# A change to a kernel

A Trainium2 kernel in raw Bass. Each change is traced through the code before it is run; then its result is given, and at the end why.

## The inputs

From the reference program:

~~~python
kernel_name = 'mk_prb_d1_jaxref_r8_63418c'
_drawn_inputs = setup_inputs
def setup_inputs(seed: int=0):
    np.random.seed(seed)
    _w = jnp.asarray
    def _L0_attn_setup():
        import jax, jax.numpy as jnp
        import numpy as np
        import math
        D_MODEL = 128
        NUM_HEADS = 16
        THETA = 10000.0
        def _rope(x, theta):
            n, d_k = (x.shape[-2], x.shape[-1])
            powers = jnp.arange(0, d_k, 2, dtype=jnp.float32) / d_k
            freqs = 1.0 / theta ** powers
            t = jnp.arange(n, dtype=jnp.float32)
            angles = jnp.outer(t, freqs)
            cos = jnp.cos(angles).astype(x.dtype)
            sin = jnp.sin(angles).astype(x.dtype)
            x_even = x[..., 0::2]
            x_odd = x[..., 1::2]
            rot_even = x_even * cos - x_odd * sin
            rot_odd = x_even * sin + x_odd * cos
            return jnp.stack([rot_even, rot_odd], axis=-1).reshape(x.shape)
        key = jax.random.key(seed)
        ks = jax.random.split(key, 5)
        B, N, D = (2, 256, D_MODEL)
        std = math.sqrt(2.0 / (D + D))
        x = jax.random.normal(ks[0], (B, N, D), dtype=jnp.float32)
        wq = jax.random.normal(ks[1], (D, D), dtype=jnp.float32) * std
        wk = jax.random.normal(ks[2], (D, D), dtype=jnp.float32) * std
        wv = jax.random.normal(ks[3], (D, D), dtype=jnp.float32) * std
        wo = jax.random.normal(ks[4], (D, D), dtype=jnp.float32) * std
        return {'x': x, 'wq': wq, 'wk': wk, 'wv': wv, 'wo': wo}
    _L0_attn_in = _L0_attn_setup()
    def _L0_ffn_setup():
        import jax, jax.numpy as jnp
        import numpy as np
        B, S, K, N = (8, 1024, 128, 128)
        key = jax.random.key(seed)
        k1, k2, k3, k4 = jax.random.split(key, 4)
        x = jax.random.normal(k1, (B, S, K), dtype=jnp.float32)
        CB = jnp.clip(jnp.round(jax.random.normal(k2, (N, K), dtype=jnp.float32) * 42.0), -127.0, 127.0)
        SCB = jax.random.uniform(k3, (N,), dtype=jnp.float32, minval=0.5, maxval=2.0)
        bias = jax.random.normal(k4, (N,), dtype=jnp.float32) * 0.02
        return {'x': x, 'CB': CB, 'SCB': SCB, 'bias': bias}
    _L0_ffn_in = _L0_ffn_setup()
    _d = {'L0_attn_x': _L0_attn_in['x'], 'L0_attn_wq': _L0_attn_in['wq'], 'L0_attn_wk': _L0_attn_in['wk'], 'L0_attn_wv': _L0_attn_in['wv'], 'L0_attn_wo': _L0_attn_in['wo'], 'L0_ffn_CB': _L0_ffn_in['CB'], 'L0_ffn_SCB': _L0_ffn_in['SCB'], 'L0_ffn_bias': _L0_ffn_in['bias']}
    _x0 = _d['L0_attn_x']
    _d['L0_attn_x'] = jax.random.normal(jax.random.fold_in(jax.random.key(seed), 1), (2, 1024, 128), dtype=_x0.dtype)
    del _x0
    return _d
def setup_inputs(seed=0):
    import zlib
    import numpy as np
    out = dict(_drawn_inputs(seed))
    spreads = {}
    factors = {'L0_attn_wq': 2.761, 'L0_attn_wk': 2.711, 'L0_ffn_bias': 8.0}
    for name, (base, spread) in spreads.items():
        noise = np.random.default_rng([zlib.crc32(name.encode()), seed]).standard_normal(out[name].shape)
        drawn = base * np.exp(spread * noise) if base else spread * noise
        out[name] = jnp.asarray(drawn.astype(out[name].dtype))
    for name, factor in factors.items():
        out[name] = (out[name] * factor).astype(out[name].dtype)
    return out
~~~

## The kernel

This version passes the check below. Parts that the changes do not touch are left out, as marked.

~~~python
from contextlib import ExitStack
import numpy as np
import concourse.bass as bass
from concourse import mybir
P = 128
BATCH, SEQ, DM = 2, 1024, 128
HEADS, DH = 16, 8
TILES = BATCH * SEQ // P
TPB = SEQ // P
HALF = 512
QUAD = 4
QUADS = BATCH * HEADS // QUAD
SLOTS = 3
PARTS = 3
GROUP = PARTS * DH
STACK = PARTS * GROUP
SHIFT = STACK
NSHIFT = 2
SCALE = float(1.0 / np.sqrt(np.float32(DH)))
EPS = 1e-5
LOWEST = -3.0e38
TWO_MINUS_ONES = float(np.frombuffer(np.array([0xBF80BF80], np.uint32).tobytes(), np.float32)[0])
F32 = mybir.dt.float32
BF16 = mybir.dt.bfloat16
ALU = mybir.AluOpType
ACT = mybir.ActivationFunctionType
FULL, D0, D1, D2 = range(4)
STEPS = [(D0, 0, 0), (D1, 0, None), (D2, 0, None)]
STEPS += [(FULL, 1, kb) for kb in range(4)]
STEPS += [(D0, 1, 4), (D1, 1, None), (D2, 1, None)]
NSTEPS = len(STEPS)
BANKS = [2 if kind == D2 else 4 for kind, _, _ in STEPS]
BANK_END = [sum(BANKS[:s + 1]) for s in range(NSTEPS)]
NBANKS = sum(BANKS)
MASKS = [{FULL: 0, D0: 1, D1: 2, D2: 1}[kind] for kind, _, _ in STEPS]
MASK_END = [sum(MASKS[:s + 1]) for s in range(NSTEPS)]
NMASKS = sum(MASKS)
LAST = {0: 2, 1: 9}
FIRST = {0: 0, 1: 3}
LAG = 2
B_RING = 3
STRIP = 32
P_RING = 5
UNITS = []
# ... lines 45 to 47 left out
NUNITS = len(UNITS)
HALF_UNITS = sum(t < TPB // 2 for t, _ in UNITS)
AHEAD = None
UNIT_BANK = [
# ... lines 52 to 60 left out
TURN_BANK = [
# ... lines 62 to 70 left out
VALUE_BANK = [
# ... lines 72 to 80 left out
SAVE_BANK = [
# ... lines 82 to 90 left out
SPLIT_MASKS = [[0, 0], [4, 9], [13, 13], [20, 24], [28, 29], [36, 40], [44, 45], [52, 56]]
def place(i, bank):
    return -1 if bank is AHEAD else NBANKS * i + bank
UNIT_AT = [[place(i - 1, b) for b in UNIT_BANK[i]] for i in range(QUADS)]
TURN_AT = [[place(i - 1, b) for b in TURN_BANK[i]] for i in range(QUADS)]
VALUE_AT = [[place(i, b) for b in VALUE_BANK[i]] for i in range(QUADS)]
SAVE_AT = [[place(i, b) for b in SAVE_BANK[i]] for i in range(QUADS)]
RING_TURNS = sorted(n for row in TURN_AT for n in row if n >= 0)
def ring_place(i, n):
    return NBANKS * i + n + sum(m < NBANKS * i + n for m in RING_TURNS)
def turn_place(i, hf):
    at = TURN_AT[i][hf]
    return at + 1 + RING_TURNS.index(at)
def unit_place(u, j):
    t, heads = UNITS[u]
    w = (t + 1) * P
    pitch = HALF if len(heads) == 2 else 256 if t == 1 else w
    return (j - heads[0]) * pitch, w
GROUPS = TILES // 2
EARLY = {250: 0, 261: 1, 270: 2, 279: 3}
TURN_BACK, PROJECT = 4, 6
TASKS = [("late", 4), ("late", 5), ("v", 0), ("v", 1), ("ffn", 0), ("ffn", 1), ("late", 6), ("max", 0), ("late", 7),
         ("max", 1)]
FIRST_TASKS = 3
TASK_AFTER = {0: (3, 0), 1: (3, 1), 3: (4, 0), 4: (4, 1), 5: (5, 0), 6: (5, 1), 8: (6, 0), 9: (6, 1), 11: (7, 0), 12: (8, 0),
              13: (8, 1)}
LATE = 4
def attention_ffn_kernel(nc, x, weights, rope, scb, bias, out):
    ctx = ExitStack()
    with ctx:
        def sb(name, shape, dt):
            return ctx.enter_context(nc.sbuf_tensor(name, shape, dt))
        def sem(name):
            return ctx.enter_context(nc.semaphore(name))
# ... lines 125 to 127 left out
        w_sb = sb("w_sb", [P, 7, DM], F32)
        rope_sb = sb("rope_sb", [P, 2, SEQ], F32)
        scb_sb = sb("scb_sb", [P, DM], F32)
        bias_sb = sb("bias_sb", [P, DM], F32)
# ... lines 132 to 137 left out
        cmask = sb("cmask", [P, SEQ], F32)
# ... lines 139 to 142 left out
        va = sb("va", [P, TPB, QUAD, 32], F32)
        qs = sb("qs", [P, SLOTS, 2, QUAD, HALF], BF16)
        ks = sb("ks", [P, SLOTS, 2, QUAD, HALF], BF16)
# ... lines 146 to 153 left out
        parts = ot[:, QUADS // 2:, :].rearrange("p a b -> p (a b)").bitcast(BF16)\
            .rearrange("p (r n t) -> p r n t", r=2, t=HALF)
        def part(c, n):
            return parts[:, (c // 2) % 2, PARTS * (c % 2) + n, :]
        masked_scores = prod[:, :, :, :].rearrange("p u m q -> p u (m q)")
        y_sb = xn
        psA = ctx.enter_context(nc.psum_tensor("psA", [P, 4 * HALF], F32))
        psB = ctx.enter_context(nc.psum_tensor("psB", [P, B_RING * HALF], F32))
        psV = ctx.enter_context(nc.psum_tensor("psV", [P, HALF], F32))
        scratch = (nc.dram_tensor("q_scratch", [HEADS, PARTS + 2, DH, BATCH * SEQ], BF16),
                   nc.dram_tensor("k_scratch", [HEADS, PARTS, DH, BATCH * SEQ], BF16))
        def bank_a(n):
            return psA[:, n * HALF:(n + 1) * HALF]
        def bank_b(n):
            return psB[:, n * HALF:(n + 1) * HALF]
        def round_bank(r, w):
            if r % 2:
                return bank_a(w)
            return bank_b(w) if w < 3 else psV[:, :]
        def task_bank(n, m):
            return round_bank(0, 2 * (n % 2) + m)
        def turn_bank(g):
            return bank_a(g) if g < 2 else task_bank(1, g - 2)
        def raw(c, m):
            if c < LATE + 2:
                at = 8 * (c % 2) + 4 * m
                return xn[:, at:at + 4, :].rearrange("p t d -> p (t d)")
            at = (2 * (c % 2) + m) * HALF
            return xnT[:, at:at + HALF]
        ffn_sb = ot[:, 2:4, :]
        def result_bank(g, n):
            if g < GROUPS - 2:
                return bank_a(n)
            late = g - (GROUPS - 2)
            return bank_a(2 * late + n) if n < 2 else round_bank(0, 2 * late + n - 2)
        x_in = [sem(f"x_in{g}") for g in range(4)]
        w_in = sem("w_in")
        w_late_in = sem("w_late_in")
        rope_in = [sem(f"rope_in{h}") for h in range(2)]
        vec_in = sem("vec_in")
        ident_ready = sem("ident_ready")
        cmask_ready = sem("cmask_ready")
        pads_ready = sem("pads_ready")
        wq_scaled = sem("wq_scaled")
        cb_scaled = sem("cb_scaled")
        ln_step = sem("ln_step")
        rstd_step = sem("rstd_step")
        rstd_ready = sem("rstd_ready")
        xn_ready = sem("xn_ready")
        xn_turned = sem("xn_turned")
        xnT_ready = sem("xnT_ready")
        projected = sem("projected")
        products = sem("products")
        rotated = sem("rotated")
        part1 = sem("part1")
# ... lines 209 to 211 left out
        scratch_out = [sem(f"scratch_out{r}") for r in range(4)]
# ... lines 213 to 237 left out
        y_ready = sem("y_ready")
        y_out = sem("y_out")
        def wait(eng, semaphore, value):
            if value > 0:
                eng.wait_ge(semaphore, value)
        def stack_loaded(i):
            return 16 * (2 * PARTS * (i // SLOTS + 1) + i // SLOTS)
        SHIFT_DMAS = 2
        ROUND_DMAS = 2 * PARTS + 2
        block = ctx.enter_context(nc.Block())
        @block.sync
        def _(sp):
            xv = x.rearrange("(t p) d -> p t d", p=P)
            for g in range(4):
                sp.dma_start(x_sb[:, 4 * g:4 * g + 4, :], xv[:, 4 * g:4 * g + 4, :]).then_inc(x_in[g], 16)
            for half in range(2):
                cols = slice(half * HALF, (half + 1) * HALF)
                sp.dma_start(rope_sb[:, :, cols], rope[:, :, cols]).then_inc(rope_in[half], 16)
            def store_part(c, n):
                tok = c // 2 * HALF
                sp.wait_ge((part1, part2, part3)[n], c + 1)
                for m in (n, PARTS + n) if c % 2 == 0 and n < 2 else (n,):
                    sp.dma_start(scratch[c % 2][:, m, :, tok:tok + HALF], part(c, n)).then_inc(scratch_out[c // 2], 16)
            def store_parts(r):
                for n in range(PARTS):
                    for c in (2 * r, 2 * r + 1):
                        store_part(c, n)
            def load_stack(i, hf):
                slot, heads, tok = i % SLOTS, slice((i % 4) * QUAD, (i % 4 + 1) * QUAD), (i // 4) * SEQ + hf * HALF
                ready = stack_in[slot][hf]
                for g in range(PARTS):
                    for source, first, stack in ((scratch[0], g, qs), (scratch[1], 0, ks)):
                        sp.dma_start(stack[g * GROUP:(g + 1) * GROUP, slot, hf, :, :],
                                     source[heads, first:first + PARTS, :, tok:tok + HALF]
                                     .rearrange("h p d t -> (p d) h t")).then_inc(ready, 16)
                if i >= SLOTS:
                    sp.dma_start(qs[SHIFT:SHIFT + NSHIFT, slot, hf, :, :],
                                 qs[SHIFT + NSHIFT:SHIFT + 2 * NSHIFT, slot, hf, :, :]).then_inc(ready, 16)
            def store_shifts(i, hf):
                slot = i % SLOTS
                sp.wait_ge(shift_split, 2 * i + hf + 1)
                for r in range(NSHIFT):
                    sp.dma_start(qs[SHIFT + r:SHIFT + r + 1, slot, hf, :, :].rearrange("r h (t q) -> r (h t) q", q=P),
                                 shiftsT[:, hf, r, :]).then_inc(shift_in[hf], 16)
            store_parts(0)
            sp.wait_ge(pads0_ready, 2)
            sp.wait_ge(scratch_out[0], 16 * ROUND_DMAS)
            load_stack(0, 0)
            store_parts(1)
            sp.wait_ge(scratch_out[1], 16 * ROUND_DMAS)
            load_stack(0, 1)
            sp.wait_ge(pads_ready, 4)
            load_stack(1, 0)
            load_stack(1, 1)
# ... lines 292 to 296 left out
            for i in range(1, QUADS):
# ... lines 298 to 301 left out
                if i + 2 < QUADS:
                    if i == 2:
                        for r in range(2, 4):
                            sp.wait_ge(scratch_out[r], 16 * ROUND_DMAS)
                    sp.wait_ge(b_filled, ring_place(i, 0))
                    load_stack(i + 2, 0)
                    load_stack(i + 2, 1)
            ov = out.rearrange("(t p) d -> p t d", p=P)
            for g in range(GROUPS):
                sp.wait_ge(y_ready, g + 1)
                sp.dma_start(ov[:, 2 * g:2 * g + 2, :], y_sb[:, 2 * g:2 * g + 2, :]).then_inc(y_out, 16)
            sp.wait_ge(y_out, 16 * GROUPS)
        @block.gpsimd
        def _(pool):
            pool.memset(ident[:, :], 0.0).then_inc(ident_ready, 1)
            pool.wait_ge(ident_ready, 1)
            pool.affine_select(out=ident[:, :], in_=ident[:, :], compare_op=ALU.not_equal, fill=1.0, base=0,
                               pattern=[[-1, P]], channel_multiplier=1).then_inc(ident_ready, 1)
            pool.memset(exponent[:, :], -0.5).then_inc(rstd_step, 1)
            def pads(stack, slot, value, ready):
                pool.memset(stack[:, slot, :, :, :].rearrange("p a h t -> p (a h t)").bitcast(F32), value)\
                    .then_inc(ready, 1)
            pads(qs, 0, 0.0, pads0_ready)
            pads(qs, 1, 0.0, pads_ready)
            for g in range(4):
                bt = slice(4 * g, 4 * g + 4)
                pool.wait_ge(ln_step, 2 * g + 2)
                pool.tensor_scalar(var_eps[:, bt], mv[:, bt, 1], EPS, None, ALU.add).then_inc(rstd_step, 1)
                pool.wait_ge(rstd_step, g + 2)
                pool.tensor_tensor(rstd[:, bt], var_eps[:, bt], exponent[:, bt], ALU.pow).then_inc(rstd_ready, 1)
            pool.memset(cmask[:, :], 0.0).then_inc(cmask_ready, 1)
            pool.wait_ge(cmask_ready, 1)
            pool.affine_select(out=cmask[:, SEQ - P:SEQ], in_=cmask[:, SEQ - P:SEQ],
                               compare_op=ALU.is_ge, fill=LOWEST, base=0, pattern=[[-1, P]],
                               channel_multiplier=1).then_inc(cmask_ready, 1)
            pads(ks, 1, TWO_MINUS_ONES, pads_ready)
            def third_part(c):
                pool.wait_ge(part2, c + 1)
                if c >= LATE:
                    pool.wait_ge(scratch_out[c // 2 - 2], 16 * ROUND_DMAS)
                left = rest[:, c % 2, :] if c < LATE else raw(c, 1)
                pool.tensor_tensor(part(c, 2), left, part(c, 1), ALU.subtract).then_inc(part3, 1)
            def rotate(c, m):
                n, cols = c - LATE, slice((c // 2 % 2) * HALF, (c // 2 % 2 + 1) * HALF)
                if m < 2:
                    pool.wait_ge(task_saved, TASKS.index(("late", c)) + 1)
                    pool.tensor_tensor(raw(c, m), raw(c, m), rope_sb[:, m, cols], ALU.mult).then_inc(late_step, 1)
                else:
                    pool.wait_ge(late_step, 2 * n + 2)
                    pool.tensor_tensor(raw(c, 0), raw(c, 0), raw(c, 1), ALU.add).then_inc(late_rotated, 1)
            def leave(c):
                pool.wait_ge(part1, c + 1)
                pool.tensor_tensor(raw(c, 1), raw(c, 0), part(c, 0), ALU.subtract).then_inc(late_rest, 1)
            third_part(0)
            third_part(1)
            third_part(2)
            third_part(3)
            pads(qs, 2, 0.0, pads_ready)
            pads(ks, 2, TWO_MINUS_ONES, pads_ready)
            for half in range(2):
                pool.wait_ge(rope_in[half], 16)
            def split_maxima(i, hf):
                n = 2 * i + hf
                high, low = shiftsT[:, hf, 0, :], shiftsT[:, hf, 1, :]
                if i == 0:
                    pool.wait_ge(task_saved, TASKS.index(("max", hf)) + 1)
                else:
                    pool.wait_ge(exp_done, turn_place(i, hf) + 1)
                wait(pool, shift_in[hf], i * (16 * SHIFT_DMAS))
                pool.tensor_copy(high, maxT[:, hf, :]).then_inc(split_step, 1)
                pool.wait_ge(split_step, n + 1)
                pool.tensor_tensor(low, maxT[:, hf, :], high, ALU.subtract).then_inc(shift_split, 1)
            def copy_v(i, hf):
                tiles, ch = (i // 4) * TPB + hf * 4, (i % 4) * (QUAD * DH)
                src = v_all[:, tiles:tiles + 4, ch:ch + QUAD * DH].rearrange("p t (h d) -> p t h d", d=DH)
                pool.tensor_copy(va[:, hf * 4:hf * 4 + 4, :, 0:DH], src).then_inc(va_ready, 1)
            def mask(i, s, m):
                kind = STEPS[s][0]
                buf = ring[:, s % P_RING, :]
                if m == 0:
                    pool.wait_ge(exp_done, ring_place(i, BANK_END[s] - 1) + 1)
                if kind == D2:
                    view = buf[:, 0:QUAD * 256].rearrange("p (h q) -> p h q", h=QUAD)[:, :, 0:P]
                else:
                    view = buf.rearrange("p (h k q) -> p h k q", h=QUAD, k=4)[:, :, 3 * m, :]
                pool.affine_select(out=view, in_=view, compare_op=ALU.is_ge, fill=0.0, base=0,
                                   pattern=[[0, QUAD], [1, P]], channel_multiplier=-1).then_inc(masked, 1)
            def add_bias(n):
                tiles = slice(4 * n, 4 * n + 4)
                pool.wait_ge(xb_ready, 4)
                pool.tensor_tensor(x_sb[:, tiles, :], x_sb[:, tiles, :],
                                   bias_sb[:, :].unsqueeze(1).to_broadcast([P, 4, DM]), ALU.add).then_inc(xb_ready, 1)
            def add_ffn(n):
                if n == 0:
                    pool.wait_ge(xn_ready, TILES)
                    pool.wait_ge(task_saved, TASKS.index(("ffn", 1)) + 1)
                tiles = slice(4 * n, 4 * n + 4)
                pool.tensor_tensor(x_sb[:, tiles, :].rearrange("p t d -> p (t d)"),
                                   x_sb[:, tiles, :].rearrange("p t d -> p (t d)"),
                                   ffn_sb[:, n // 2, (n % 2) * HALF:(n % 2 + 1) * HALF], ALU.add).then_inc(xb_ready, 1)
            pool.wait_ge(vec_in, 32)
            pool.wait_ge(w_late_in, 16)
            pool.tensor_scalar(scb_sb[:, :], scb_sb[:, :], 1.0 / 127.0, None, ALU.mult).then_inc(cb_scaled, 1)
            pool.memset(va[:, :, :, :], 0.0).then_inc(cb_scaled, 1)
            pool.wait_ge(cb_scaled, 2)
            pool.tensor_tensor(w_sb[:, 6, :], w_sb[:, 6, :], scb_sb[:, :], ALU.mult).then_inc(cb_scaled, 1)
            pool.memset(va[:, :, :, DH:DH + 1], 1.0).then_inc(cb_scaled, 1)
            def rotate_all(c):
                for m in range(3):
                    rotate(c, m)
            rotate_all(4)
            rotate_all(5)
            split_maxima(0, 0)
# ... lines 415 to 421 left out
            def splits(done):
                for i in range(1, QUADS):
                    for hf in range(2):
                        if SPLIT_MASKS[i][hf] == done:
                            split_maxima(i, hf)
            def steps(i, which):
                done = i * NMASKS + MASK_END[which[0]] - MASKS[which[0]]
                for s in which:
                    for m in range(MASKS[s]):
                        mask(i, s, m)
                        done += 1
                        splits(done)
            for i in range(QUADS):
                wait(pool, pv_done, i * NSTEPS - 3)
                if i == 0:
                    pool.wait_ge(task_saved, TASKS.index(("v", 1)) + 1)
                copy_v(i, 0)
                steps(i, (0,))
# ... lines 440 to 455 left out
                    third_part(6)
                    third_part(7)
                steps(i, (8, 9))
        @block.scalar
        def _(act):
            act.dma_start(w_sb[:, 0:4, :], weights[:, 0:4, :]).then_inc(w_in, 16)
            act.wait_ge(x_in[3], 16)
            act.dma_start(w_sb[:, 4:7, :], weights[:, 4:7, :]).then_inc(w_late_in, 16)
            act.dma_start(scb_sb[:, :], scb.partition_broadcast(P)).then_inc(vec_in, 16)
            act.dma_start(bias_sb[:, :], bias.partition_broadcast(P)).then_inc(vec_in, 16)
            act.wait_ge(w_in, 16)
            act.activation(w_sb[:, 0:2, :], w_sb[:, 0:2, :], ACT.Copy, scale=SCALE).then_inc(wq_scaled, 1)
            def turned_rows(g):
                act.wait_ge(xn_turned, g + 1)
                act.activation(xnT[:, g * HALF:(g + 1) * HALF], turn_bank(g), ACT.Copy).then_inc(xnT_ready, 1)
            def parts_of(c, n):
                if c < LATE:
                    act.wait_ge((rotated, rest1)[n], c + 1)
                    source = (rot, rest)[n][:, c % 2, :]
                else:
                    act.wait_ge((late_rotated, late_rest)[n], c - LATE + 1)
                    act.wait_ge(scratch_out[c // 2 - 2], 16 * ROUND_DMAS)
                    source = raw(c, n)
                act.activation(part(c, n), source, ACT.Copy).then_inc((part1, part2)[n], 1)
            def save_task(n):
                kind, c = TASKS[n]
                act.wait_ge(task_filled, n + 1)
                if kind == "max":
                    act.activation(maxT[:, c, :], task_bank(n, 0)[0:16, 0:P], ACT.Copy).then_inc(task_saved, 1)
                    return
                for m in range(2):
                    if kind == "late":
                        dst = raw(c, m)
                    elif kind == "v":
                        dst = v_all[:, 8 * c + 4 * m:8 * c + 4 * m + 4, :].rearrange("p t d -> p (t d)")
                    else:
                        dst = ffn_sb[:, c, m * HALF:(m + 1) * HALF]
                    last = act.activation(dst, task_bank(n, m), ACT.Copy)
                last.then_inc(task_saved, 1)
            turned_rows(0)
            turned_rows(1)
            for r in range(LATE // 2):
                for n in range(2):
                    parts_of(2 * r, n)
                    parts_of(2 * r + 1, n)
                if r == 0:
                    turned_rows(2)
                    turned_rows(3)
            for n in range(len(TASKS) - 1):
                save_task(n)
            for n in range(2):
                parts_of(4, n)
                parts_of(5, n)
            save_task(len(TASKS) - 1)
            def save_maxima(i, hf):
                e = turn_place(i, hf)
                act.wait_ge(b_filled, e + 1)
                act.wait_ge(shift_split, 2 * i + hf - 1)
                act.activation(maxT[:, hf, :], bank_b(e % B_RING)[0:16, 0:P], ACT.Copy).then_inc(exp_done, 1)
            def exps(i, s, then=None):
                wait(act, pv_done, i * NSTEPS + s - P_RING + 1)
                for n in range(BANK_END[s] - BANKS[s], BANK_END[s]):
                    k = n - (BANK_END[s] - BANKS[s])
                    e = ring_place(i, n)
                    act.wait_ge(b_filled, e + 1)
                    act.activation(ring[:, s % P_RING, k * HALF:(k + 1) * HALF], bank_b(e % B_RING), ACT.Exp)\
                        .then_inc(exp_done, 1)
                    if then:
                        then(n)
            def save(i, hf):
                act.wait_ge(pv_done, i * NSTEPS + LAST[hf] + 1)
                act.activation(ot[:, i, hf * HALF:(hf + 1) * HALF], psV[:, :], ACT.Copy).then_inc(ot_saved, 1)
            PARTS_AFTER = {(0, 0): (6, 0), (0, 1): (7, 0), (0, 4): (6, 1), (0, 5): (7, 1)}
            def copy_turned(g):
                act.wait_ge(on_turned, g + 1)
                if g >= 2:
                    act.wait_ge(y_filled, g - 1)
                act.activation(onT[:, g % 2, :], result_bank(g, 2)[:, 0:2 * P], ACT.Copy).then_inc(onT_ready, 1)
# ... lines 534 to 554 left out
        def _(dve):
            def statistics(g):
                dve.wait_ge(x_in[g], 16)
                for t in range(4 * g, 4 * g + 4):
                    last = dve.bn_stats(stats[:, t, :], x_sb[:, t, :])
                last.then_inc(ln_step, 1)
                dve.wait_ge(ln_step, 2 * g + 1)
                for t in range(4 * g, 4 * g + 4):
                    last = dve.bn_aggr(mv[:, t, :], stats[:, t, :])
                last.then_inc(ln_step, 1)
            def normalise(g):
                dve.wait_ge(rstd_ready, g + 1)
                for t in range(4 * g, 4 * g + 4):
                    dve.tensor_scalar(xn[:, t, :], x_sb[:, t, :], mv[:, t, 0:1], rstd[:, t:t + 1],
                                      ALU.subtract, ALU.mult).then_inc(xn_ready, 1)
            dve.memset(ks[:, 0, :, :, :].rearrange("p a h t -> p (a h t)").bitcast(F32), TWO_MINUS_ONES)\
                .then_inc(pads0_ready, 1)
            statistics(0)
            statistics(1)
            normalise(0)
            statistics(2)
            normalise(1)
            statistics(3)
            normalise(2)
            normalise(3)
            def leave(c):
                dve.wait_ge(part1, c + 1)
                if c >= 2:
                    dve.wait_ge(part3, c - 1)
                dve.tensor_tensor(rest[:, c % 2, :], rot[:, c % 2, :], part(c, 0),
                                  ALU.subtract).then_inc(rest1, 1)
            for c in range(LATE):
                r, w = divmod(c, 2)
                dve.wait_ge(rope_in[r], 16)
                cols = slice((r % 2) * HALF, (r % 2 + 1) * HALF)
                dve.wait_ge(projected, c + 1)
                for m in range(2):
                    dve.tensor_tensor(prod[:, c % 2, m, :], round_bank(r, 2 * w + m), rope_sb[:, m, cols],
                                      ALU.mult).then_inc(products, 1)
                dve.wait_ge(products, 2 * c + 2)
                dve.tensor_tensor(rot[:, c % 2, :], prod[:, c % 2, 0, :], prod[:, c % 2, 1, :],
                                  ALU.add).then_inc(rotated, 1)
                if c % 2:
                    leave(c - 1)
                    leave(c)
            def maximum(i, u):
                t, heads = UNITS[u]
                dve.wait_ge(a_filled, i * NUNITS + u + 1)
                for j in heads:
                    at, w = unit_place(u, j)
                    col = j * 4 + t % 4
                    last = dve.tensor_tensor_reduce(masked_scores[:, u % 2, at:at + w],
                                                    psA[:, (u % 2) * SEQ + at:(u % 2) * SEQ + at + w],
                                                    cmask[:, SEQ - w:SEQ], 1.0, LOWEST, ALU.add, ALU.max,
                                                    mx[:, i % 2, t // 4, col:col + 1])
                last.then_inc(a_drained, 1)
            dve.wait_ge(cmask_ready, 2)
            for i in range(QUADS):
                for u in range(NUNITS):
                    maximum(i, u)
            dve.wait_ge(part3, 8)
            def normalise_heads(g):
                dve.wait_ge(o_turned, g + 1)
                both = psA[:, 0:SEQ] if g < GROUPS - 1 else psA[:, SEQ:2 * SEQ]
                heads = both.rearrange("p (h c) -> p h c", c=32)
                if g >= 2:
                    dve.wait_ge(on_turned, g - 1)
                dve.reciprocal(rden[:, g % 2, :], heads[:, :, DH]).then_inc(recip_ready, 1)
                dve.wait_ge(recip_ready, g + 1)
                dve.tensor_tensor(on[:, g % 2, :].rearrange("p (h d) -> p h d", d=DH), heads[:, :, 0:DH],
                                  rden[:, g % 2, :].unsqueeze(2).to_broadcast([P, 2 * HEADS, DH]),
                                  ALU.mult).then_inc(on_ready, 1)
            def result(g):
                dve.wait_ge(y_filled, g + 1)
                dve.tensor_tensor(y_sb[:, 2 * g:2 * g + 2, :].rearrange("p t d -> p (t d)"),
                                  result_bank(g, 3)[:, 0:2 * P],
                                  x_sb[:, 2 * g:2 * g + 2, :].rearrange("p t d -> p (t d)"),
                                  ALU.add).then_inc(y_ready, 1)
            for g in range(GROUPS - 2):
                normalise_heads(g)
                if g == 0:
                    dve.wait_ge(xb_ready, 8)
                result(g)
            normalise_heads(GROUPS - 2)
# ... lines 639 to 642 left out
        def _(pe):
            pe.wait_ge(ident_ready, 2)
            def turn_rows(g):
                for t in range(4 * g, 4 * g + 4):
                    pe.wait_ge(xn_ready, t + 1)
                    mm = pe.transpose(turn_bank(g)[:, (t % 4) * P:(t % 4 + 1) * P], xn[:, t, :], ident[:, :])
                mm.then_inc(xn_turned, 1)
            def project_round(r):
                pe.wait_ge(xnT_ready, r + 1)
                for w in range(4):
                    mm = pe.matmul(round_bank(r, w), w_sb[:, w, :], xnT[:, r * HALF:(r + 1) * HALF],
                                   start=True, stop=True)
                    if w % 2:
                        mm.then_inc(projected, 1)
            turn_rows(0)
            turn_rows(1)
            pe.wait_ge(wq_scaled, 1)
            project_round(0)
            project_round(1)
            pe.wait_ge(products, 4)
            turn_rows(2)
            turn_rows(3)
            def task(n, m):
                kind, c = TASKS[n]
                if m == 0:
                    pe.wait_ge(xnT_ready, 4 if n else 3)
                    if n >= 2:
                        pe.wait_ge(task_saved, n - 1)
                    if kind == "v":
                        pe.wait_ge(w_late_in, 16)
                    if kind == "ffn":
                        pe.wait_ge(cb_scaled, 4)
                if kind == "max":
                    turn_maxima(0, c, task_bank(n, 0)).then_inc(task_filled, 1)
                    return
                if kind == "late":
                    mm = pe.matmul(task_bank(n, m), w_sb[:, 2 * (c % 2) + m, :],
                                   xnT[:, (c // 2) * HALF:(c // 2 + 1) * HALF], start=True, stop=True)
                else:
                    for t in range(4):
                        at = (TPB * c + 4 * m + t) * P
                        mm = pe.matmul(task_bank(n, m)[:, t * P:(t + 1) * P], xnT[:, at:at + P],
                                       w_sb[:, 4 if kind == "v" else 6, :], start=True, stop=True)
                if m == 1:
                    mm.then_inc(task_filled, 1)
            def stack(tensor, i, j, start, size):
                half, at = divmod(start, HALF)
                return tensor[:, i % SLOTS, half, j, at:at + size]
            def score_tile(psum, at, size, keys, queries):
                for strip in range(0, P, STRIP):
                    mm = pe.matmul(psum[strip:strip + STRIP, at:at + size], keys[:, strip:strip + STRIP], queries,
                                   start=True, stop=True)
                return mm
            def scores(i, u):
                t, heads = UNITS[u]
                if u in (0, HALF_UNITS):
                    pe.wait_ge(stack_in[i % SLOTS][u // HALF_UNITS], stack_loaded(i))
                wait(pe, a_drained, i * NUNITS + u - 1)
                for j in heads:
# ... lines 702 to 706 left out
            def turn_maxima(i, hf, to):
                pe.wait_ge(a_drained, i * NUNITS + (NUNITS if hf else HALF_UNITS))
                return pe.matmul(to[0:16, 0:P], mx[:, i % 2, hf, :], ident[:, :], start=True, stop=True)
            def turn_in_ring(i, hf):
                e = turn_place(i, hf)
                wait(pe, exp_done, e - B_RING + 1)
                turn_maxima(i, hf, bank_b(e % B_RING)).then_inc(b_filled, 1)
# ... lines 714 to 731 left out
            def values(i, s):
                kind, hf, kb = STEPS[s]
                if kind == FULL:
                    pe.wait_ge(exp_done, ring_place(i, BANK_END[s] - 1) + 1)
                else:
                    pe.wait_ge(masked, i * NMASKS + MASK_END[s])
                if s == FIRST[hf]:
                    wait(pe, ot_saved, 2 * i + hf)
                if s == 0 or s == 7:
                    pe.wait_ge(va_ready, 2 * i + (s == 7) + 1)
                if kind in (FULL, D0):
                    pieces = [(kb, 0, HALF, 0)]
                elif kind == D1:
                    pieces = [(4 * hf + 1, P, HALF, 0), (4 * hf + 3, 3 * P, HALF, 3 * P)]
                else:
                    pieces = [(4 * hf + 2, 2 * P, 256, 0)]
                for b, q0, pitch, at in pieces:
                    for j in range(QUAD):
                        src = ring[:, s % P_RING, j * pitch + at:j * pitch + at + HALF - q0]
                        mm = pe.matmul(psV[32 * j:32 * j + 32, q0:HALF], va[:, b, j, :], src,
                                       start=(s == FIRST[hf]), stop=(s == LAST[hf]))
                mm.then_inc(pv_done, 1)
# ... lines 754 to 760 left out
                        if TURN_AT[i][hf] == n:
                            turn_in_ring(i, hf)
                for i in range(QUADS):
                    for s in range(NSTEPS):
                        if VALUE_AT[i][s] == n:
                            values(i, s)
            for n in range(FIRST_TASKS):
                for m in range(2):
                    task(n, m)
            pe.wait_ge(products, 8)
            for i in range(2):
                for u in range(NUNITS):
                    if UNIT_AT[i][u] < 0:
                        scores(i, u)
                        if i == 0 and u in TASK_AFTER:
                            task(*TASK_AFTER[u])
            task(len(TASKS) - 1, 0)
            pe.wait_ge(task_saved, len(TASKS))
            pe.wait_ge(cb_scaled, 4)
            def turn_tile(to, tile, moving):
                for strip in range(0, P, STRIP):
                    mm = pe.matmul(to[strip:strip + STRIP, :], tile[:, strip:strip + STRIP], moving, start=True, stop=True)
                return mm
            def turn(g, m, quads=range(4)):
                b, q = divmod(2 * g, TPB)
# ... lines 786 to 801 left out
            def turn_back(g):
                pe.wait_ge(on_ready, g + 1)
                if 0 < g < GROUPS - 2:
                    pe.wait_ge(onT_ready, g)
                for m in range(2):
                    mm = turn_tile(result_bank(g, 2)[:, m * P:(m + 1) * P], on[:, g % 2, m * P:(m + 1) * P], ident[:, :])
                mm.then_inc(on_turned, 1)
            def project(g):
                pe.wait_ge(onT_ready, g + 1)
                if 0 < g < GROUPS - 2:
                    pe.wait_ge(y_ready, g)
                for m in range(2):
                    mm = turn_tile(result_bank(g, 3)[:, m * P:(m + 1) * P], onT[:, g % 2, m * P:(m + 1) * P], w_sb[:, 5, :])
                mm.then_inc(y_filled, 1)
            def early(n):
                if n - PROJECT in EARLY:
                    project(EARLY[n - PROJECT])
                if n - TURN_BACK in EARLY:
                    turn_back(EARLY[n - TURN_BACK])
                for m in range(2):
                    if n - m in EARLY:
                        turn(EARLY[n - m], m)
# ... lines 824 to 844 left out
def rope_tables():
    powers = np.arange(0, DH, 2, dtype=np.float32) / np.float32(DH)
    freqs = (np.float32(1.0) / np.power(np.float32(10000.0), powers)).astype(np.float32)
    angles = np.outer(np.arange(SEQ, dtype=np.float32), freqs).astype(np.float32)
    cos, sin = np.cos(angles), np.sin(angles)
    table = np.empty((P, 2, SEQ), np.float32)
    for ch in range(P):
        f = (ch % DH) // 2
        table[ch, 0] = cos[:, f]
        table[ch, 1] = sin[:, f] if ch % 2 else -sin[:, f]
    return table
def kernel(L0_attn_x, L0_attn_wq, L0_attn_wk, L0_attn_wv, L0_attn_wo, L0_ffn_CB, L0_ffn_SCB, L0_ffn_bias):
    import concourse.bacc as bacc
    from concourse.bass_utils import run_bass_kernel_spmd
    swap = np.arange(P) ^ 1
    wq, wk = np.asarray(L0_attn_wq), np.asarray(L0_attn_wk)
    weights = np.stack([wq.T, wq[swap].T, wk.T, wk[swap].T, np.asarray(L0_attn_wv).T,
                        np.asarray(L0_attn_wo).T, np.asarray(L0_ffn_CB).T], axis=1)
    arrays = {
        "x": np.ascontiguousarray(L0_attn_x).reshape(BATCH * SEQ, DM),
        "weights": np.ascontiguousarray(weights),
        "rope": rope_tables(),
        "scb": np.ascontiguousarray(L0_ffn_SCB),
        "bias": np.ascontiguousarray(L0_ffn_bias),
    }
    nc = bacc.Bacc("TRN2", target_bir_lowering=False, num_devices=1)
    args = [nc.dram_tensor(n, a.shape, mybir.dt.from_np(a.dtype), kind="ExternalInput").ap() for n, a in arrays.items()]
    y = nc.dram_tensor("y", (BATCH * SEQ, DM), F32, kind="ExternalOutput").ap()
    attention_ffn_kernel(nc, *args, y)
    r = run_bass_kernel_spmd(nc, [arrays], core_ids=[0])
    return r.results[0]["y"].reshape(BATCH, SEQ, DM)
~~~

## The check

Each version is built for the chip and then run in the instruction-level simulator with its race detector on. The run must end, and the outputs must be finite and agree with the reference within bounds. A version can fail by a data race, a semaphore race, a deadlock, NaN or inf, wrong values, a read of memory that it has not written, or a refusal by the build. The simulator fills memory that was never written with NaN and refuses most reads of bytes that still belong to an earlier tile.

## Change 1, to the kernel above

~~~diff
--- before.py
+++ after.py
@@ -109,10 +109,10 @@
 GROUPS = TILES // 2
 EARLY = {250: 0, 261: 1, 270: 2, 279: 3}
 TURN_BACK, PROJECT = 4, 6
-TASKS = [("late", 4), ("late", 5), ("v", 0), ("v", 1), ("ffn", 0), ("ffn", 1), ("late", 6), ("max", 0), ("late", 7),
+TASKS = [("v", 0), ("ffn", 0), ("late", 4), ("late", 5), ("v", 1), ("ffn", 1), ("late", 6), ("max", 0), ("late", 7),
          ("max", 1)]
 FIRST_TASKS = 3
-TASK_AFTER = {0: (3, 0), 1: (3, 1), 3: (4, 0), 4: (4, 1), 5: (5, 0), 6: (5, 1), 8: (6, 0), 9: (6, 1), 11: (7, 0), 12: (8, 0),
+TASK_AFTER = {2: (3, 0), 3: (3, 1), 5: (4, 0), 6: (4, 1), 7: (5, 0), 8: (5, 1), 9: (6, 0), 10: (6, 1), 11: (7, 0), 12: (8, 0),
               13: (8, 1)}
 LATE = 4
 def attention_ffn_kernel(nc, x, weights, rope, scb, bias, out):
@@ -160,8 +160,8 @@
         psA = ctx.enter_context(nc.psum_tensor("psA", [P, 4 * HALF], F32))
         psB = ctx.enter_context(nc.psum_tensor("psB", [P, B_RING * HALF], F32))
         psV = ctx.enter_context(nc.psum_tensor("psV", [P, HALF], F32))
-        scratch = (nc.dram_tensor("q_scratch", [HEADS, PARTS + 2, DH, BATCH * SEQ], BF16),
-                   nc.dram_tensor("k_scratch", [HEADS, PARTS, DH, BATCH * SEQ], BF16))
+        scratch = [nc.dram_tensor(f"{name}_scratch", [BATCH * SEQ // HALF, HEADS // QUAD, PARTS, DH * QUAD, HALF], BF16)
+                   for name in ("q", "k")]
         def bank_a(n):
             return psA[:, n * HALF:(n + 1) * HALF]
         def bank_b(n):
@@ -196,6 +196,7 @@
         pads_ready = sem("pads_ready")
         wq_scaled = sem("wq_scaled")
         cb_scaled = sem("cb_scaled")
+        va_set = sem("va_set")
         ln_step = sem("ln_step")
         rstd_step = sem("rstd_step")
         rstd_ready = sem("rstd_ready")
@@ -241,9 +242,10 @@
             if value > 0:
                 eng.wait_ge(semaphore, value)
         def stack_loaded(i):
-            return 16 * (2 * PARTS * (i // SLOTS + 1) + i // SLOTS)
+            return 16 * (STACK_DMAS * (i // SLOTS + 1) + i // SLOTS)
         SHIFT_DMAS = 2
-        ROUND_DMAS = 2 * PARTS + 2
+        ROUND_DMAS = 2 * PARTS
+        STACK_DMAS = PARTS + 1
         block = ctx.enter_context(nc.Block())
         @block.sync
         def _(sp):
@@ -253,23 +255,26 @@
             for half in range(2):
                 cols = slice(half * HALF, (half + 1) * HALF)
                 sp.dma_start(rope_sb[:, :, cols], rope[:, :, cols]).then_inc(rope_in[half], 16)
+            sp.dma_start(w_sb[:, 4:7, :], weights[:, 4:7, :]).then_inc(w_late_in, 16)
+            sp.dma_start(scb_sb[:, :], scb.partition_broadcast(P)).then_inc(vec_in, 16)
+            sp.dma_start(bias_sb[:, :], bias.partition_broadcast(P)).then_inc(vec_in, 16)
             def store_part(c, n):
-                tok = c // 2 * HALF
                 sp.wait_ge((part1, part2, part3)[n], c + 1)
-                for m in (n, PARTS + n) if c % 2 == 0 and n < 2 else (n,):
-                    sp.dma_start(scratch[c % 2][:, m, :, tok:tok + HALF], part(c, n)).then_inc(scratch_out[c // 2], 16)
+                sp.dma_start(scratch[c % 2][c // 2, :, n, :, :], part(c, n)).then_inc(scratch_out[c // 2], 16)
             def store_parts(r):
                 for n in range(PARTS):
                     for c in (2 * r, 2 * r + 1):
                         store_part(c, n)
             def load_stack(i, hf):
-                slot, heads, tok = i % SLOTS, slice((i % 4) * QUAD, (i % 4 + 1) * QUAD), (i // 4) * SEQ + hf * HALF
+                slot, rows, block = i % SLOTS, i % 4, (i // 4) * 2 + hf
                 ready = stack_in[slot][hf]
+                queries = scratch[0][block, rows, :, :, :].rearrange("p (d h) t -> p d (h t)", h=QUAD)
                 for g in range(PARTS):
-                    for source, first, stack in ((scratch[0], g, qs), (scratch[1], 0, ks)):
-                        sp.dma_start(stack[g * GROUP:(g + 1) * GROUP, slot, hf, :, :],
-                                     source[heads, first:first + PARTS, :, tok:tok + HALF]
-                                     .rearrange("h p d t -> (p d) h t")).then_inc(ready, 16)
+                    sp.dma_start(qs[g * GROUP:(g + 1) * GROUP, slot, hf, :, :].rearrange("r h t -> r (h t)"),
+                                 queries[g, :, :].unsqueeze(0).to_broadcast([PARTS, DH, QUAD * HALF])).then_inc(ready, 16)
+                keys = scratch[1][block, rows, :, :, :].rearrange("p (d h) t -> (p d) (h t)", h=QUAD)
+                sp.dma_start(ks[0:STACK, slot, hf, :, :].rearrange("r h t -> r (h t)"),
+                             keys.unsqueeze(0).to_broadcast([PARTS, GROUP, QUAD * HALF])).then_inc(ready, 16)
                 if i >= SLOTS:
                     sp.dma_start(qs[SHIFT:SHIFT + NSHIFT, slot, hf, :, :],
                                  qs[SHIFT + NSHIFT:SHIFT + 2 * NSHIFT, slot, hf, :, :]).then_inc(ready, 16)
@@ -322,19 +327,23 @@
                 pool.memset(stack[:, slot, :, :, :].rearrange("p a h t -> p (a h t)").bitcast(F32), value)\
                     .then_inc(ready, 1)
             pads(qs, 0, 0.0, pads0_ready)
-            pads(qs, 1, 0.0, pads_ready)
+            pool.memset(cmask[:, :], 0.0).then_inc(cmask_ready, 1)
+            pool.wait_ge(cmask_ready, 1)
+            pool.affine_select(out=cmask[:, SEQ - P:SEQ], in_=cmask[:, SEQ - P:SEQ],
+                               compare_op=ALU.is_ge, fill=LOWEST, base=0, pattern=[[-1, P]],
+                               channel_multiplier=1).then_inc(cmask_ready, 1)
             for g in range(4):
                 bt = slice(4 * g, 4 * g + 4)
                 pool.wait_ge(ln_step, 2 * g + 2)
                 pool.tensor_scalar(var_eps[:, bt], mv[:, bt, 1], EPS, None, ALU.add).then_inc(rstd_step, 1)
                 pool.wait_ge(rstd_step, g + 2)
                 pool.tensor_tensor(rstd[:, bt], var_eps[:, bt], exponent[:, bt], ALU.pow).then_inc(rstd_ready, 1)
-            pool.memset(cmask[:, :], 0.0).then_inc(cmask_ready, 1)
-            pool.wait_ge(cmask_ready, 1)
-            pool.affine_select(out=cmask[:, SEQ - P:SEQ], in_=cmask[:, SEQ - P:SEQ],
-                               compare_op=ALU.is_ge, fill=LOWEST, base=0, pattern=[[-1, P]],
-                               channel_multiplier=1).then_inc(cmask_ready, 1)
-            pads(ks, 1, TWO_MINUS_ONES, pads_ready)
+                if g == 2:
+                    pool.wait_ge(vec_in, 32)
+                    pool.wait_ge(w_late_in, 16)
+                    pool.tensor_scalar(scb_sb[:, :], scb_sb[:, :], 1.0 / 127.0, None, ALU.mult).then_inc(cb_scaled, 1)
+                    pool.wait_ge(cb_scaled, 1)
+                    pool.tensor_tensor(w_sb[:, 6, :], w_sb[:, 6, :], scb_sb[:, :], ALU.mult).then_inc(cb_scaled, 1)
             def third_part(c):
                 pool.wait_ge(part2, c + 1)
                 if c >= LATE:
@@ -356,8 +365,12 @@
             third_part(1)
             third_part(2)
             third_part(3)
-            pads(qs, 2, 0.0, pads_ready)
-            pads(ks, 2, TWO_MINUS_ONES, pads_ready)
+            for slot in (1, 2):
+                pads(qs, slot, 0.0, pads_ready)
+                pads(ks, slot, TWO_MINUS_ONES, pads_ready)
+            pool.memset(va[:, :, :, :], 0.0).then_inc(va_set, 1)
+            pool.wait_ge(va_set, 1)
+            pool.memset(va[:, :, :, DH:DH + 1], 1.0).then_inc(va_set, 1)
             for half in range(2):
                 pool.wait_ge(rope_in[half], 16)
             def split_maxima(i, hf):
@@ -399,13 +412,6 @@
                 pool.tensor_tensor(x_sb[:, tiles, :].rearrange("p t d -> p (t d)"),
                                    x_sb[:, tiles, :].rearrange("p t d -> p (t d)"),
                                    ffn_sb[:, n // 2, (n % 2) * HALF:(n % 2 + 1) * HALF], ALU.add).then_inc(xb_ready, 1)
-            pool.wait_ge(vec_in, 32)
-            pool.wait_ge(w_late_in, 16)
-            pool.tensor_scalar(scb_sb[:, :], scb_sb[:, :], 1.0 / 127.0, None, ALU.mult).then_inc(cb_scaled, 1)
-            pool.memset(va[:, :, :, :], 0.0).then_inc(cb_scaled, 1)
-            pool.wait_ge(cb_scaled, 2)
-            pool.tensor_tensor(w_sb[:, 6, :], w_sb[:, 6, :], scb_sb[:, :], ALU.mult).then_inc(cb_scaled, 1)
-            pool.memset(va[:, :, :, DH:DH + 1], 1.0).then_inc(cb_scaled, 1)
             def rotate_all(c):
                 for m in range(3):
                     rotate(c, m)
@@ -459,10 +465,6 @@
         @block.scalar
         def _(act):
             act.dma_start(w_sb[:, 0:4, :], weights[:, 0:4, :]).then_inc(w_in, 16)
-            act.wait_ge(x_in[3], 16)
-            act.dma_start(w_sb[:, 4:7, :], weights[:, 4:7, :]).then_inc(w_late_in, 16)
-            act.dma_start(scb_sb[:, :], scb.partition_broadcast(P)).then_inc(vec_in, 16)
-            act.dma_start(bias_sb[:, :], bias.partition_broadcast(P)).then_inc(vec_in, 16)
             act.wait_ge(w_in, 16)
             act.activation(w_sb[:, 0:2, :], w_sb[:, 0:2, :], ACT.Copy, scale=SCALE).then_inc(wq_scaled, 1)
             def turned_rows(g):
@@ -494,14 +496,17 @@
                 last.then_inc(task_saved, 1)
             turned_rows(0)
             turned_rows(1)
-            for r in range(LATE // 2):
-                for n in range(2):
-                    parts_of(2 * r, n)
-                    parts_of(2 * r + 1, n)
-                if r == 0:
-                    turned_rows(2)
-                    turned_rows(3)
-            for n in range(len(TASKS) - 1):
+            for n in range(2):
+                parts_of(0, n)
+                parts_of(1, n)
+            save_task(0)
+            turned_rows(2)
+            parts_of(2, 0)
+            turned_rows(3)
+            parts_of(3, 0)
+            parts_of(2, 1)
+            parts_of(3, 1)
+            for n in range(1, len(TASKS) - 1):
                 save_task(n)
             for n in range(2):
                 parts_of(4, n)
@@ -572,18 +577,15 @@
             statistics(0)
             statistics(1)
             normalise(0)
+            normalise(1)
             statistics(2)
-            normalise(1)
-            statistics(3)
-            normalise(2)
-            normalise(3)
             def leave(c):
                 dve.wait_ge(part1, c + 1)
                 if c >= 2:
                     dve.wait_ge(part3, c - 1)
                 dve.tensor_tensor(rest[:, c % 2, :], rot[:, c % 2, :], part(c, 0),
                                   ALU.subtract).then_inc(rest1, 1)
-            for c in range(LATE):
+            def rotate(c):
                 r, w = divmod(c, 2)
                 dve.wait_ge(rope_in[r], 16)
                 cols = slice((r % 2) * HALF, (r % 2 + 1) * HALF)
@@ -592,11 +594,21 @@
                     dve.tensor_tensor(prod[:, c % 2, m, :], round_bank(r, 2 * w + m), rope_sb[:, m, cols],
                                       ALU.mult).then_inc(products, 1)
                 dve.wait_ge(products, 2 * c + 2)
+                if c >= 2:
+                    dve.wait_ge(part1, c - 1)
                 dve.tensor_tensor(rot[:, c % 2, :], prod[:, c % 2, 0, :], prod[:, c % 2, 1, :],
                                   ALU.add).then_inc(rotated, 1)
-                if c % 2:
-                    leave(c - 1)
-                    leave(c)
+            rotate(0)
+            rotate(1)
+            leave(0)
+            leave(1)
+            normalise(2)
+            statistics(3)
+            rotate(2)
+            normalise(3)
+            rotate(3)
+            leave(2)
+            leave(3)
             def maximum(i, u):
                 t, heads = UNITS[u]
                 dve.wait_ge(a_filled, i * NUNITS + u + 1)
@@ -655,23 +667,21 @@
                     if w % 2:
                         mm.then_inc(projected, 1)
             turn_rows(0)
-            turn_rows(1)
             pe.wait_ge(wq_scaled, 1)
             project_round(0)
+            turn_rows(1)
             project_round(1)
             pe.wait_ge(products, 4)
-            turn_rows(2)
-            turn_rows(3)
             def task(n, m):
                 kind, c = TASKS[n]
                 if m == 0:
-                    pe.wait_ge(xnT_ready, 4 if n else 3)
+                    pe.wait_ge(xnT_ready, 4 if n else 2)
                     if n >= 2:
                         pe.wait_ge(task_saved, n - 1)
                     if kind == "v":
                         pe.wait_ge(w_late_in, 16)
                     if kind == "ffn":
-                        pe.wait_ge(cb_scaled, 4)
+                        pe.wait_ge(cb_scaled, 2)
                 if kind == "max":
                     turn_maxima(0, c, task_bank(n, 0)).then_inc(task_filled, 1)
                     return
@@ -764,9 +774,14 @@
                     for s in range(NSTEPS):
                         if VALUE_AT[i][s] == n:
                             values(i, s)
-            for n in range(FIRST_TASKS):
-                for m in range(2):
-                    task(n, m)
+            task(0, 0)
+            task(0, 1)
+            turn_rows(2)
+            turn_rows(3)
+            task(1, 0)
+            task(1, 1)
+            task(2, 0)
+            task(2, 1)
             pe.wait_ge(products, 8)
             for i in range(2):
                 for u in range(NUNITS):
@@ -776,7 +791,7 @@
                             task(*TASK_AFTER[u])
             task(len(TASKS) - 1, 0)
             pe.wait_ge(task_saved, len(TASKS))
-            pe.wait_ge(cb_scaled, 4)
+            pe.wait_ge(va_set, 2)
             def turn_tile(to, tile, moving):
                 for strip in range(0, P, STRIP):
                     mm = pe.matmul(to[strip:strip + STRIP, :], tile[:, strip:strip + STRIP], moving, start=True, stop=True)
@@ -849,16 +864,17 @@
     cos, sin = np.cos(angles), np.sin(angles)
     table = np.empty((P, 2, SEQ), np.float32)
     for ch in range(P):
-        f = (ch % DH) // 2
-        table[ch, 0] = cos[:, f]
-        table[ch, 1] = sin[:, f] if ch % 2 else -sin[:, f]
+        d = ch // QUAD % DH
+        table[ch, 0] = cos[:, d // 2]
+        table[ch, 1] = sin[:, d // 2] if d % 2 else -sin[:, d // 2]
     return table
 def kernel(L0_attn_x, L0_attn_wq, L0_attn_wk, L0_attn_wv, L0_attn_wo, L0_ffn_CB, L0_ffn_SCB, L0_ffn_bias):
     import concourse.bacc as bacc
     from concourse.bass_utils import run_bass_kernel_spmd
-    swap = np.arange(P) ^ 1
+    rows = np.arange(P).reshape(HEADS // QUAD, QUAD, DH).transpose(0, 2, 1).reshape(P)
+    swap = rows ^ 1
     wq, wk = np.asarray(L0_attn_wq), np.asarray(L0_attn_wk)
-    weights = np.stack([wq.T, wq[swap].T, wk.T, wk[swap].T, np.asarray(L0_attn_wv).T,
+    weights = np.stack([wq[rows].T, wq[swap].T, wk[rows].T, wk[swap].T, np.asarray(L0_attn_wv).T,
                         np.asarray(L0_attn_wo).T, np.asarray(L0_ffn_CB).T], axis=1)
     arrays = {
         "x": np.ascontiguousarray(L0_attn_x).reshape(BATCH * SEQ, DM),
~~~

### Trace

1. Hunks in order.
- TASKS is reordered; TASK_AFTER has new keys.
- Both DRAM scratches become `[4, 4, 3, 32, 512]`.
- `va_set` is new. ROUND_DMAS goes from 8 to 6; STACK_DMAS = 4.
- sync: three input DMAs are moved here, with a new `store_part` and a new `load_stack`.
- pool: cmask moves earlier, the CB scaling sits after rstd group 2, pads of slots 1 and 2 and the `va` memsets come after `third_part(3)`, and the old block goes.
- act: the DMAs go, and save_task(0), turned_rows and parts_of are interleaved.
- dve: normalise, statistics, rotate and leave are reordered, with one added part1 wait.
- pe: turn_rows and project_round are interleaved, the first tasks are unrolled, and waits change for xnT_ready, cb_scaled and va_set.
- Host: rope table and weight rows are permuted.

2. Channel permutation. `reshape(4,4,8).transpose(0,2,1)` gives new channel ch = 32r + 4d + j the old channel 32r + 8j + d. The rope line takes `d = ch // QUAD % DH`, which is that d. `swap = rows ^ 1` flips d's low bit in old numbering. The sign follows `d % 2`, as the old `ch % 2` did. For ch = 5: d = 1, j = 1, old channel 9, swap 8, +sin. Old channel 9 also had +sin with cos[:, 0]. wv is not permuted, and copy_v still reads `(h d)`. The maps agree.

3. Scratch store. `scratch[c % 2][c // 2, :, n, :, :]` is [4,32,512] against part [128,512]. The passing store already paired [16,8,512] with [128,512]. Partition 32r+x goes to block c//2, row r, part n, inner x = 4d+j. One DMA per (c, n) makes 3 × 2 = 6 per round, which equals ROUND_DMAS. The waits `16 * ROUND_DMAS` = 96 ask for the full total, including those before parts c ≥ 4 reuse the part buffers.

4. Stack load. queries is `p (d h) t -> p d (h t)`: strides are d 2048, h 512, t 1, so (h t) merges to 2048 contiguous. Row g is [8,2048], broadcast to [3,8,2048] = 24 rows, matching destination rows 24g..24g+23. Keys: p stride is 16384 = 8 × 2048, so (p d) merges to 24 rows, and three copies give 72 = STACK. Do all part pairs still appear? Group g now multiplies q part g by k parts 0, 1, 2. Before, it multiplied q parts g, g+1, g+2 cyclically by k parts 0, 1, 2. Both give nine distinct pairs. Within each, the row is d and the free index h is j, as `tensor[:, slot, half, j, ...]` expects. A repeated source is allowed in a DMA. The destination names each element once, and its partitions come from dim 0.

5. Blocks and counts. i=0 uses blocks 0 and 1, guarded by scratch_out[0] and [1]. i=4 uses blocks 2 and 3, loaded at loop i=2 after the waits on scratch_out[2] and [3]. stack_in per load gets 3+1 = 4 DMAs, plus the shift restore when i ≥ 3. `stack_loaded(3)` = 16·(4·2+1) = 144: 64 + 64 + 16. It agrees. For i=7: 16·(12+2) = 224, and slot 1 gets 4+5+5 = 14 DMAs. It agrees. The local name `block` in load_stack does not affect the outer Block.

6. Input DMAs. vec_in reaches 32 and w_late_in 16. Pool waits for both before scaling scb, then `wait_ge(cb_scaled, 1)`, then the multiply gives 2. PE's ffn task waits for 2, and v waits on w_late_in. Later add_bias reads bias_sb in pool order after the vec_in wait.

7. Removed block. Its memset of `va` now increments va_set to 1, pool waits for 1, and the ones column makes 2. copy_v comes after the va_set 1 wait and touches only columns 0:DH. PE waits `va_set, 2` before any values. Pads make four increments; sync waits for 4 before slot 1. Slot 0 uses pads0_ready 2.

8. PE banks. turn_rows(0) writes a0; project_round(0) writes b0, b1, b2, psV; turn_rows(1) writes a1. project_round(1) overwrites a0..a3 after xnT_ready 2, so ACT has read a0 and a1. products 4 frees b0..psV. Task 0 (v 0) writes b0 and b1 and reads xnT 0:1024, covered by `4 if n else 2`. turn_rows(2) takes b2, turn_rows(3) psV. Is task 1 in b2/psV too early? It waits xnT_ready 4, after ACT's copies of both. Task 2 in b0/b1 waits task_saved 1. Scores into psA still wait products 8. No bank is shared unsynchronised.

9. Task buffers. late 4 and 5 save into xn tiles 0:8 and 8:16. ACT has passed turned_rows(3) by then, so all transposes have read xn. late 6 saves into xnT 0:1024 and late 7 into 1024:2048; v and ffn occupy indices 0, 1, 4, 5, all before index 6. MATMULs complete in program order, so task_filled 7 covers them. ffn saves go to ot rows 2 and 3, while parts use rows 4:8. Pool waits through TASKS.index: late 4 → 3, late 5 → 4, v 1 → 5, ffn 1 → 6. Tasks 3 to 8 each appear once per m in TASK_AFTER, max with m = 0 only; all keys are below the unit count implied by the old keys (13).

10. DVE hazards. rotate(2) overwrites rot[:, 0]: ACT's read is covered by `part1, c - 1` = 1, and leave(0) came earlier on DVE than the products that `dve.wait_ge(products, 2 * c + 2)` counts. rotate(3) waits for 2. leave(2) rereads rot[:, 0] after part1 3, which implies rotated 3. rest[:, 0] is overwritten after part3 1, which follows part2 1, so both readers are finished. normalise(2) reads mv after rstd_ready 3, which follows ln_step 6.

11. Deadlock walk. DVE: stats 0, 1, normalise 0, 1, stats 2. Pool follows with rstd 0..2 and the scaling, then waits ln_step 8. DVE rotate(0) needs PE's projection, which needs xnT_ready 1: available. leave(0) needs part1 from ACT: available after rotate(0). normalise(2) needs rstd_ready 3: available. ACT save_task(0) needs task_filled 1, which needs products 4, xnT_ready 2 and w_late_in: available. ACT turned_rows(2) needs xn_ready 12: normalise(2). ACT parts_of(2,0) needs rotated 3: rotate(2) follows stats 3 and projected 3. Pool g=3 then gives rstd_ready 4, normalise(3) gives xn_ready 16, PE turns rows 3 and ACT copies them. ACT parts_of(3,0) needs rotate(3), which follows normalise(3).

12. Remainder of that walk. ACT parts_of(2,1) needs leave(2), which needs part3 1. Pool's third_part(0) is reached after g=3, and part2 1 came before. Sync finishes store_parts(0) and (1), and pads follow third_part(3) without needing sync. Task 3 after unit 2 waits task_saved 2, given by ACT after parts_of(3,1). No cycle appears.

13. cmask. The memset and select are chained by cmask_ready 1, and DVE still waits for 2. No printed line puts cmask on other bytes; declarations such as v_all are left out, so an alias there cannot be checked.

14. Weighing. No fault is found. The riskiest new access is task 0 and turn_rows(2)/(3) in the ring banks, closed by `pe.wait_ge(products, 4)` and the xnT_ready 4 wait of task 1. For the values, it is the broadcast stack load, closed by the matching counts of steps 4 and 5. Residual doubt lies in left-out waits and in whether the builder takes the [24,2048] against [3,8,2048] shapes. The forecast is a pass.

Verdict before the run: it passes the check (chance of passing: 83 in 100).

### Result

The version passed the check. It also gave the right result on a Trainium2 chip.

## Why change 1 passed

A near version failed with a data race:

~~~text
PsumBankConflict: PSUM bank conflict (core 0): Activation READ(psB) and the earlier PE WRITE(psB) both use PSUM bank 6, partitions 0-31, and nothing orders them: the earlier instruction is PE instruction #32 and engine Activation is only synchronized with PE instructions through #28.
Prior Instruction I-2060 :  PE Matmult out=[dt.float32@psB_set+1408:[[1536, 128], [1, 128]]] in=[dt.float32@w_sb_set+768:[[896, 128], [1, 128]], dt.float32@xnT_set+384:[[2048, 128], [1, 128]]] start_tensor_calc=True stop_tensor_calc=True tile_size=(128, 128) tile_position=(0, 0) 
[cut]
~~~

From that version to this one:

~~~diff
--- before.py
+++ after.py
@@ -676,5 +676,5 @@
                 kind, c = TASKS[n]
                 if m == 0:
-                    pe.wait_ge(xnT_ready, 2 if n < 2 else 4)
+                    pe.wait_ge(xnT_ready, 4 if n else 2)
                     if n >= 2:
                         pe.wait_ge(task_saved, n - 1)
@@ -778,7 +778,7 @@
             task(0, 1)
             turn_rows(2)
+            turn_rows(3)
             task(1, 0)
             task(1, 1)
-            turn_rows(3)
             task(2, 0)
             task(2, 1)
~~~

Why it holds: banks of the new early tasks. `turn_bank(2)` and `task_bank(1, 0)` are both `bank_b(2)`; `turn_bank(3)` and `task_bank(1, 1)` are both psV. The change puts `turn_rows(2)` and `turn_rows(3)` between tasks 0 and 1. ACT must copy both banks out before task 1 writes them. `pe.wait_ge(xnT_ready, 4 if n else 2)` ensures that, and `turn_rows(3)` stands before `task(1, 0)`, so the count of 4 can be reached.

The near version waited `2 if n < 2 else 4`. Two is enough for the columns of xnT that ffn 0 reads, but says nothing of ACT's read of `turn_bank(2)`. The message names that write: `w_sb_set+768` is index 6, the CB weights; `xnT_set+384` is the fourth tile; `psB_set+1408` is 1024 + 384, in `bank_b(2)`. So it is the last matmul of `task(1, 0)`, #32. ACT is ordered through #28, which fits the last transpose of `turn_rows(2)`, four matmuls earlier. The reader is likely `turned_rows(2)`.

By the code, `turn_rows(3)` there also followed `task(1, 1)` in psV, overwriting an unsaved result; no message shows this.

The rule comes from the message and the Trainium skill's PSUM page: engines sharing a bank and quadrant must be ordered.

The trace in hindsight. Step 8 decided it: it asked whether task 1 enters b2 and psV too early and closed that with the xnT_ready wait of 4. Step 11 adds that `turn_rows(3)` is reachable before that wait. One slip, in step 9: "below the unit count implied by the old keys (13)". The largest key is 13, so the count implied is at least 14; TASK_AFTER still runs every task. The pass settles for this run the doubts of steps 13 and 14: an alias of cmask, the left-out waits, and the [24,2048] against [3,8,2048] shapes.

To carry over. When tasks are moved between transposes that share their PSUM banks, check that the wait before the task's first matmul counts the other engine's reads of those banks, not only the data the task reads, and that the count can be reached.
